# A change to a kernel

A Trainium2 kernel in Tile. Each change is traced through the code before it is run; then its result is given, and at the end why.

## The inputs

From the reference program:

~~~python
kernel_name = 'mk_macaron_d1_jaxref_r8_848dd0'
~~~

The reference program's inputs, by name, type and shape:

~~~text
L0_attn_x: float32 [8, 256, 128]
L0_attn_Wq: float32 [128, 128]
L0_attn_bq: float32 [128]
L0_attn_Wk: float32 [128, 32]
L0_attn_bk: float32 [32]
L0_attn_Wv: float32 [128, 32]
L0_attn_bv: float32 [32]
L0_attn_Wo: float32 [128, 128]
L0_attn_bo: float32 [128]
L0_ffn_Wqkv: float32 [6, 128, 3072]
L0_ffn_q_scale: float32 [6, 64]
L0_ffn_k_scale: float32 [6, 64]
L0_ffn_Wo: float32 [6, 1024, 128]
L0_ffn_ln_g: float32 [6, 128]
L0_ffn_ln_b: float32 [6, 128]
L0_ffn_W1: float32 [6, 128, 682]
L0_ffn_b1: float32 [6, 682]
L0_ffn_W2: float32 [6, 341, 128]
L0_ffn_b2: float32 [6, 128]
~~~

## The kernel

This version passes the check below. Lines that stand in the diff are not repeated here, as marked.

~~~python
# ... lines 1 to 3 stand in the diff
import concourse.tile as tile
from concourse import mybir
from concourse._compat import with_exitstack
F32 = mybir.dt.float32
F32R = mybir.dt.float32r
BF16 = mybir.dt.bfloat16
AF = mybir.ActivationFunctionType
ALU = mybir.AluOpType
AX = mybir.AxisListType
PSUM = bass.MemoryType.PSUM
B, T, D = 8, 256, 128
H, DH, W = 16, 64, 32
DEPTH = 6
DI = 341
NEG = -1e30
EPS = 1e-5
def _constants():
    f = np.float32
    half = np.arange(0, DH, 2, dtype=f)
    inv = (f(1.0) / np.power(f(10000.0), half / f(DH))).astype(f)
    t = np.arange(T, dtype=f)
    fr = (t[:, None] * inv[None, :]).astype(f)
    base = ((half + f(0.4 * DH)) / f(1.4 * DH)).astype(f)
    power = ((t - f(T // 2)) / f(W // 2)).astype(f)
    sc = np.power(base[None, :], power[:, None]).astype(f)
    iv = (f(1.0) / sc).astype(f)
    cos, sin = np.cos(fr).astype(f), np.sin(fr).astype(f)
    two = lambda a: np.concatenate([a, a], -1)
    sg = lambda a: np.concatenate([-a, a], -1)
    rope = np.stack([two(cos * sc), sg(sin * sc), two(cos * iv), sg(sin * iv)])
    rope = rope.reshape(4, 2, 128, DH).transpose(2, 0, 1, 3)
    fg = np.exp(-(np.arange(0, 8, 2, dtype=f) / f(8)) * np.log(f(10000.0))).astype(f)
    an = (t[:, None] * fg[None, :]).astype(f)
    cg, sn = np.cos(an).astype(f), np.sin(an).astype(f)
    c8 = np.repeat(cg, 2, axis=1)
    s8 = np.stack([-sn, sn], -1).reshape(T, 8)
    rg = np.stack([c8, s8]).reshape(2, 2, 128, 8).transpose(2, 0, 1, 3)
    r = np.arange(128) % W
    w = np.arange(128) // W
    key = np.arange(W)
    prev = np.where(key[None, :] >= r[:, None], 0.0, NEG)
    own = np.where(key[None, :] <= r[:, None], 0.0, NEG)
    m1 = np.concatenate([prev, own], 1)
    m0 = m1.copy()
    m0[w == 0, :W] = NEG
    lm = np.stack([m0, m1], 1)
    i = np.arange(128)
    ca = np.where(i[None, :] <= i[:, None], 0.0, NEG)
    cm = np.concatenate([np.zeros((128, 128)), ca], 1)
    cent = np.eye(128) - 1.0 / 128
    mean = np.full((128, 128), 1.0 / 128)
    return {
        "c_rope": np.ascontiguousarray(rope.reshape(128, -1), f),
        "c_rg": np.ascontiguousarray(rg.reshape(128, -1), f),
        "c_lm": np.ascontiguousarray(lm.reshape(128, -1), f),
        "c_cm": np.ascontiguousarray(cm, f),
        "c_id": np.eye(128, dtype=f),
# ... lines 61 to 84 stand in the diff
    mean = load_const("c_mean", 128)
    rope = load_const("c_rope", 4 * 2 * DH).rearrange("p (k t d) -> p k t d", k=4, t=2)
    rg = load_const("c_rg", 32).rearrange("p (k t d) -> p k t d", k=2, t=2)
    identb = const.tile([128, 128], BF16, name="identb")
# ... lines 89 to 291 stand in the diff
                            mm(orow[:, 128:256].rearrange("p (w r) -> p w r", w=4), v1, Dd[:, 5:9, dc], start=True, stop=False)
                        elif step == 1:
                            mm(orow[:, 128:160], v0, Dd[:, 4, dc], start=False, stop=True)
# ... lines 295 to 391 stand in the diff
                for e in range(2):
# ... lines 393 to 402 stand in the diff
                    V.tensor_copy(Q3[:, :, s, :], hf[:, 0:16, :])
                V.tensor_copy(Q3[:, :, 2, :], lf[:, 0:16, :])
                for j in range(4):
# ... lines 406 to 425 stand in the diff
                            gi = gb * per + i
# ... lines 427 to 447 stand in the diff
                            for kt in range(t + 1):
# ... lines 449 to 479 stand in the diff
def kernel(**inputs):
    import concourse.bacc as bacc
    from concourse.bass_utils import run_bass_kernel_spmd
    nc = bacc.Bacc("TRN2", target_bir_lowering=False, num_devices=1)
    arrays = {n: np.ascontiguousarray(inputs[n]) for n in _INS}
    arrays.update(_constants())
    aps = {n: nc.dram_tensor(n, v.shape, mybir.dt.from_np(v.dtype), kind="ExternalInput").ap() for n, v in arrays.items()}
    out = nc.dram_tensor("out", (B, T, D), F32, kind="ExternalOutput").ap()
    with tile.TileContext(nc) as tc:
        body(tc, out, aps)
    r = run_bass_kernel_spmd(nc, [arrays], core_ids=[0])
    return r.results[0]["out"]
~~~

## The check

Each version is built for the chip and then run in the instruction-level simulator with its race detector on. The run must end, and the outputs must be finite and agree with the reference within bounds. A version can fail by a data race, a semaphore race, a deadlock, NaN or inf, wrong values, a read of memory that it has not written, or a refusal by the build. The simulator fills memory that was never written with NaN and refuses most reads of bytes that still belong to an earlier tile. Tile gives a tile its slot at its first write; tiles of one tag take their slots in the order in which the code first writes them, while other ready work may be reordered; a deadlock over slots is found when the kernel is built.

## Change 1, to the kernel above

~~~diff
--- before.py
+++ after.py
@@ -1,3 +1,4 @@
+import heapq
 from contextlib import ExitStack
 import numpy as np
 import concourse.bass as bass
@@ -61,24 +62,48 @@
         "c_cent": np.ascontiguousarray(cent, f),
         "c_mean": np.ascontiguousarray(mean, f),
     }
+CFG = dict(order=1, big=3, gen=2, pw=7, wst=2, t1=5, t2=1, sq=1, QT=2, KT=2, Vt=4, e=1, p=2, PT=2, D=2, OT=2, fb=1, xs=2, wo=1, tab=2, na=0, P=16.0, tF=48.0, tL=235.0, dL=3.0, tO=48.0, tG=100.0,
+           K=dict(xs=-3.0, pjA=0.0, V0=1.3, pjB=1.95, V1=5.0, t1A=1.5, t2A=2.6, t1B=3.75, t2B=4.9, ssA=6.0, ssB=7.2, nA=8.3, nB=9.6, norm=10.1,
+                  T=19.25, S=24.35, max=28.0, sub=29.1, exp=30.4, den=31.6, Pn=32.9, tr=40.4, dma=41.7, hhA=53.65, hhB=55.0, Wo=59.8, X=61.5),
+           F=dict(cent=14.3, var=29.6, xn=33.0, gate=45.6, act=61.6, w2=77.8, res=80.3))
+class InOrder:
+    def __init__(self, tc, engine):
+        self.tc, self.engine, self.last = tc, engine, None
+    def __getattr__(self, name):
+        call = getattr(self.engine, name)
+        def issue(*args, **kw):
+            r = call(*args, **kw)
+            if self.last is not None:
+                info = mybir.DependencyInfo(mybir.DependencyClass.NoSync, mybir.DependencyReason.DATA)
+                self.tc.add_manual_dep(r.ins, self.last, info, reason="issue order")
+            self.last = r.ins.name
+            return r
+        return issue
 @with_exitstack
 def body(ctx: ExitStack, tc: tile.TileContext, out: bass.AP, a: dict, plan=None):
     nc = tc.nc
+    C = CFG
+    K = C["K"]
     pool = lambda name, bufs, **kw: ctx.enter_context(tc.tile_pool(name=name, bufs=bufs, **kw))
     const = pool("const", 1)
-    p1 = pool("p1", 1)
-    p2 = pool("p2", 2)
-    p3 = pool("p3", 3)
-    pw = pool("pw", 8)
-    ps_pj = pool("ps_pj", 2, space=PSUM)
-    ps_tr = pool("ps_tr", 1, space=PSUM)
-    ps_s = pool("ps_s", 2, space=PSUM)
-    ps_ms = pool("ps_ms", 3, space=PSUM)
-    mm = nc.tensor.matmul
-    V, S, G = nc.vector, nc.scalar, nc.gpsimd
+    sb = pool("sb", 2)
+    dram = pool("dram", 1, space=bass.MemoryType.DRAM)
+    ps_b = pool("ps_b", C["big"], space=PSUM)
+    ps_g = pool("ps_g", C["gen"], space=PSUM)
+    if C["order"]:
+        V, S, G, PE, SP = (InOrder(tc, e) for e in (nc.vector, nc.scalar, nc.gpsimd, nc.tensor, nc.sync))
+    else:
+        V, S, G, PE, SP = nc.vector, nc.scalar, nc.gpsimd, nc.tensor, nc.sync
+    mm = PE.matmul
+    def tl(shape, tag, bufs, dt=F32):
+        return sb.tile(shape, dt, tag=tag, name=tag, bufs=bufs)
+    def gen():
+        return ps_g.tile([128, 512], F32, tag="gen", name="gen")
+    def big():
+        return ps_b.tile([128, 1024], F32, tag="big", name="big")
     def load_const(name, cols):
         t = const.tile([128, cols], F32, name=name)
-        nc.sync.dma_start(t, a[name])
+        SP.dma_start(t, a[name])
         return t
     ident = load_const("c_id", 128)
     cent = load_const("c_cent", 128)
@@ -89,203 +114,252 @@
     V.tensor_copy(identb, ident)
     lmask = const.tile([128, 2, 64], BF16, name="lmask")
     cmask = const.tile([128, 256], BF16, name="cmask")
-    mst = p1.tile([128, 256], F32, tag="mst", name="mst")
-    nc.sync.dma_start(mst[:, 0:128], a["c_lm"])
+    mst = tl([128, 512], "sq", C["sq"])
+    SP.dma_start(mst[:, 0:128], a["c_lm"])
+    SP.dma_start(mst[:, 128:384], a["c_cm"])
     V.tensor_copy(lmask.rearrange("p t k -> p (t k)"), mst[:, 0:128])
-    mst = p1.tile([128, 256], F32, tag="mst", name="mst2")
-    nc.sync.dma_start(mst, a["c_cm"])
-    V.tensor_copy(cmask, mst)
+    V.tensor_copy(cmask, mst[:, 128:384])
     epsc = const.tile([128, 1], F32, name="epsc")
     V.memset(epsc, EPS)
-    XR = const.tile([128, B, T], F32, name="XR")
+    XRd = dram.tile([128, B, T], F32, name="XRd")
     X = const.tile([128, B, T + 1], F32, name="X")
     G.memset(X, 0.0)
     Ds = []
-    for i in range(3):
+    for i in range(C["D"]):
         d = const.tile([128, 9, 256], F32, name=f"D{i}")
         G.memset(d, 0.0)
         Ds.append(d)
     def split(hi, lo, src):
         S.copy(hi, src)
-        V.tensor_tensor(lo, src, hi.bitcast(F32), ALU.subtract)
+        G.tensor_tensor(lo, src, hi.bitcast(F32), ALU.subtract)
     def mm3(ps, lh, ll, rh, rl):
         mm(ps, lh, rh, start=True, stop=False)
         mm(ps, lh, rl, start=False, stop=False)
         mm(ps, ll, rh, start=False, stop=True)
-    def layernorm(src, n):
-        pc = ps_ms.tile([128, 512], F32, tag="ms", name="ln_c")
-        mm(pc[:, :n], cent, src, start=True, stop=True)
-        sq = p1.tile([128, n], F32, tag="ln_sq", name="ln_sq")
-        S.activation(sq, pc[:, :n], AF.Square)
-        mm(pc[:, n : 2 * n], mean, sq, start=True, stop=True)
-        var = pc[:, n : 2 * n]
-        r0 = p1.tile([128, n], F32, tag="ln_r", name="ln_r")
+    def ln_centre(src, n):
+        pc = gen()[:, :n]
+        mm(pc, cent, src, start=True, stop=True)
+        xc = tl([128, n], "ln_c", C["fb"])
+        S.copy(xc, pc)
+        sq = tl([128, n], "ln_s", C["fb"])
+        S.activation(sq, pc, AF.Square)
+        return xc, sq
+    def ln_scale(sq, n):
+        var = gen()[:, :n]
+        mm(var, mean, sq, start=True, stop=True)
+        r0 = tl([128, n], "ln_r", C["fb"])
         S.activation(r0, var, AF.Ln, bias=epsc)
         S.activation(r0, r0, AF.Exp, scale=-0.5)
-        t = p1.tile([128, n], F32, tag="ln_t", name="ln_t")
+        t = tl([128, n], "ln_s", C["fb"])
         V.scalar_tensor_tensor(t, var, EPS, r0, ALU.add, ALU.mult)
         G.tensor_tensor(t, t, r0, ALU.mult)
         V.scalar_tensor_tensor(t, t, 3.0, r0, ALU.subtract, ALU.mult)
-        return pc[:, :n], t
+        return t
+    def layernorm(src, n):
+        xc, sq = ln_centre(src, n)
+        return xc, ln_scale(sq, n)
     def load_qkv(l, blk):
-        st = p2.tile([128, 512], F32, tag="wst", name=f"wst{l}_{blk}")
-        nc.sync.dma_start(st, a["L0_ffn_Wqkv"][l, :, blk * 512 : (blk + 1) * 512])
-        wh = pw.tile([128, 512], F32R, tag="wh", name=f"wh{l}_{blk}")
-        wl = pw.tile([128, 512], F32R, tag="wl", name=f"wl{l}_{blk}")
-        G.tensor_copy(wh, st)
+        st = tl([128, 512], "wst", C["wst"])
+        SP.dma_start(st, a["L0_ffn_Wqkv"][l, :, blk * 512 : (blk + 1) * 512])
+        wh = tl([128, 512], "wh", C["pw"], F32R)
+        wl = tl([128, 512], "wl", C["pw"], F32R)
+        G.tensor_scalar(wh, st, 1.0, None, ALU.mult)
         G.tensor_tensor(wl, st, wh.bitcast(F32), ALU.subtract)
         return wh, wl
-    def load_small(l):
-        L = {}
-        wo = p2.tile([128, 8, 128], F32, tag="wo", name=f"wo{l}")
-        nc.sync.dma_start(wo, a["L0_ffn_Wo"][l].rearrange("(c p) d -> p c d", p=128))
-        L["wo"] = wo
-        w2 = p2.tile([128, 3, 128], F32, tag="w2", name=f"w2{l}")
+    def load_wo(l):
+        wo = tl([128, 8, 128], "wo", C["wo"])
+        SP.dma_start(wo, a["L0_ffn_Wo"][l].rearrange("(c p) d -> p c d", p=128))
+        layers[l]["wo"] = wo
+    def load_ffn(l):
+        L = layers[l]
+        w2 = tl([128, 3, 128], "w2", 1)
         G.memset(w2[64:128, 2, :], 0.0)
-        nc.sync.dma_start(w2[:, 0:2, :], a["L0_ffn_W2"][l, 0:256].rearrange("(c p) d -> p c d", p=128))
-        nc.sync.dma_start(w2[0:85, 2, :], a["L0_ffn_W2"][l, 256:341])
+        SP.dma_start(w2[:, 0:2, :], a["L0_ffn_W2"][l, 0:256].rearrange("(c p) d -> p c d", p=128))
+        SP.dma_start(w2[0:85, 2, :], a["L0_ffn_W2"][l, 256:341])
         L["w2"] = w2
-        w1 = p1.tile([128, 2, 384], F32, tag="w1s", name=f"w1s{l}")
+        w1 = tl([128, 2, 384], "w1s", 1)
         G.memset(w1[:, :, DI:384], 0.0)
-        nc.sync.dma_start(w1[:, :, 0:DI], a["L0_ffn_W1"][l].rearrange("p (g f) -> p g f", g=2))
-        cols = p2.tile([128, 10], F32, tag="cols", name=f"cols{l}")
+        SP.dma_start(w1[:, :, 0:DI], a["L0_ffn_W1"][l].rearrange("p (g f) -> p g f", g=2))
+        cols = tl([128, 10], "cols", 2)
         G.memset(cols, 0.0)
         for g in range(2):
             for c in range(3):
                 n = 128 if c < 2 else 85
                 o = g * DI + c * 128
-                nc.sync.dma_start(cols[0:n, 3 * g + c : 3 * g + c + 1], a["L0_ffn_b1"][l, o : o + n].rearrange("(p o) -> p o", o=1))
+                SP.dma_start(cols[0:n, 3 * g + c : 3 * g + c + 1], a["L0_ffn_b1"][l, o : o + n].rearrange("(p o) -> p o", o=1))
         for i, nm in enumerate(("L0_ffn_ln_g", "L0_ffn_ln_b", "L0_ffn_b2")):
-            nc.sync.dma_start(cols[:, 6 + i : 7 + i], a[nm][l].rearrange("(p o) -> p o", o=1))
+            SP.dma_start(cols[:, 6 + i : 7 + i], a[nm][l].rearrange("(p o) -> p o", o=1))
         L["cols"] = cols
-        pb = ps_ms.tile([128, 512], F32, tag="ms", name=f"pb{l}")
+        pb = gen()
         for i in range(6):
             mm(pb[:, i : i + 1], w1[:, i // 3, (i % 3) * 128 : (i % 3 + 1) * 128], cols[:, 7:8], start=True, stop=True)
-        b1 = p2.tile([128, 6], F32, tag="b1", name=f"b1{l}")
+        b1 = tl([128, 6], "b1", 2)
         V.tensor_tensor(b1, pb[:, 0:6], cols[:, 0:6], ALU.add)
         L["b1"] = b1
         w1f = w1.rearrange("p g f -> p (g f)")
         G.tensor_scalar(w1f, w1f, cols[:, 6:7], -0.5, ALU.mult, ALU.mult)
-        w1h = p2.tile([128, 6, 128], F32R, tag="w1h", name=f"w1h{l}")
-        w1l = p2.tile([128, 6, 128], F32R, tag="w1l", name=f"w1l{l}")
+        w1h = tl([128, 6, 128], "w1h", 1, F32R)
+        w1l = tl([128, 6, 128], "w1l", 1, F32R)
         w1hf = w1h.rearrange("p c f -> p (c f)")
-        G.tensor_copy(w1hf, w1f)
+        G.tensor_scalar(w1hf, w1f, 1.0, None, ALU.mult)
         G.tensor_tensor(w1l.rearrange("p c f -> p (c f)"), w1f, w1hf.bitcast(F32), ALU.subtract)
         L["w1"] = (w1h, w1l)
-        sb = p1.tile([128, 4, DH], F32, tag="scb", name=f"scb{l}")
+    def load_tab(l):
+        layers[l] = L = {}
+        sc = tl([128, 4, DH], "scb", 1)
         for i, nm in enumerate(("L0_ffn_q_scale", "L0_ffn_k_scale")):
             row = a[nm][l].rearrange("(o d) -> o d", o=1)
-            nc.sync.dma_start(sb[:, 2 * i, :], row.broadcast_to([128, DH]))
-            nc.sync.dma_start(sb[:, 2 * i + 1, 0:32], row[:, 32:64].broadcast_to([128, 32]))
-            nc.sync.dma_start(sb[:, 2 * i + 1, 32:64], row[:, 0:32].broadcast_to([128, 32]))
-        tb = p2.tile([128, 4, 2, DH], F32, tag="tab", name=f"tab{l}")
+            SP.dma_start(sc[:, 2 * i, :], row.broadcast_to([128, DH]))
+            SP.dma_start(sc[:, 2 * i + 1, 0:32], row[:, 32:64].broadcast_to([128, 32]))
+            SP.dma_start(sc[:, 2 * i + 1, 32:64], row[:, 0:32].broadcast_to([128, 32]))
+        tb = tl([128, 2, 2, 2, DH], "tab", C["tab"])
         for t in range(2):
-            G.tensor_tensor(tb[:, :, t, :], rope[:, :, t, :], sb, ALU.mult)
+            for cs in range(2):
+                G.tensor_tensor(tb[:, t, cs], rope[:, cs::2, t, :], sc[:, cs::2, :], ALU.mult)
         L["tab"] = tb
-        return L
     dcount = [0]
-    def attn_unit(l, b, o, L, xs):
-        xh, xl = xs
+    def attn_chain(u):
+        l, b, o = u["l"], u["b"], u["o"]
+        L = layers[l]
+        if o == 0:
+            yield K["xs"]
+            xh = tl([128, T], "xh", C["xs"], F32R)
+            xl = tl([128, T], "xl", C["xs"], F32R)
+            split(xh, xl, X[:, b, 0:T])
+            xs[b] = (xh, xl)
         tb = L["tab"]
-        QT = p2.tile([128, 4, T], F32, tag="QT", name="QT")
-        KT = p2.tile([128, 4, T], F32, tag="KT", name="KT")
-        Vt = p2.tile([128, 2, 512], F32, tag="Vt", name="Vt")
+        ss = tl([128, 2, 16], "ss", 2)
+        raw = []
+        for t, (tm, tv) in enumerate(((K["pjA"], K["V0"]), (K["pjB"], K["V1"]))):
+            tok = slice(t * 128, (t + 1) * 128)
+            yield tm
+            xh, xl = xs[b]
+            ps = big()
+            for kd in range(2):
+                wh, wl = L["qkv"][kd * 2 + o]
+                mm3(ps[:, kd * 512 : kd * 512 + 512], xh[:, tok], xl[:, tok], wh, wl)
+            yield K["t1" + "AB"[t]]
+            sq = tl([128, 1024], "sq", C["sq"])
+            S.activation(sq, ps, AF.Square)
+            t1 = tl([128, 1024], "t1", C["t1"])
+            t2 = tl([128, 1024], "t2", C["t2"])
+            V.tensor_tensor(t1.rearrange("p (k h d) -> p k h d", k=2, h=8), ps.rearrange("p (k h d) -> p k h d", k=2, h=8),
+                            tb[:, t, 0].rearrange("p k (o d) -> p k o d", o=1).broadcast_to([128, 2, 8, DH]), ALU.mult)
+            yield K["t2" + "AB"[t]]
+            t2v = t2.rearrange("p (k h y d) -> p k h y d", k=2, h=8, y=2)
+            psv = ps.rearrange("p (k h y d) -> p k h y d", k=2, h=8, y=2)
+            sv = tb[:, t, 1].rearrange("p k (o y d) -> p k o y d", o=1, y=2).broadcast_to([128, 2, 8, 2, 32])
+            V.tensor_tensor(t2v, psv[:, :, :, ::-1, :], sv, ALU.mult)
+            yield K["ss" + "AB"[t]]
+            V.tensor_reduce(ss[:, t, :], sq.rearrange("p (h d) -> p h d", h=16), AX.X, ALU.add)
+            G.tensor_tensor(t1, t1, t2, ALU.add)
+            raw.append(t1)
+        yield K["nA"]
+        ssf = ss.rearrange("p t h -> p (t h)")
+        V.tensor_scalar(ssf, ssf, 1e-24, None, ALU.max)
+        r0 = tl([128, 32], "r0", 2)
+        S.activation(r0, ssf, AF.Ln)
+        S.activation(r0, r0, AF.Exp, scale=-0.5)
+        yield K["nB"]
+        V.tensor_tensor(ssf, ssf, r0, ALU.mult)
+        V.tensor_tensor(ssf, ssf, r0, ALU.mult)
+        V.tensor_scalar(ssf, ssf, -0.5, 1.5, ALU.mult, ALU.add)
+        V.tensor_tensor(r0, r0, ssf, ALU.mult)
+        for t in range(2):
+            yield K["norm"] + 1.9 * t
+            t1v = raw[t].rearrange("p (h d) -> p h d", h=16)
+            rn = r0[:, t * 16 : t * 16 + 16].rearrange("p (h o) -> p h o", o=1)
+            G.tensor_tensor(t1v, t1v, rn.broadcast_to([128, 16, DH]), ALU.mult)
+        c0 = K["T"]
+        QT = tl([128, 4, T], "QT", C["QT"])
+        KT = tl([128, 4, T], "KT", C["KT"])
         for t in range(2):
             tok = slice(t * 128, (t + 1) * 128)
-            raw = []
-            ss = p3.tile([128, 16], F32, tag="ss", name="ss")
-            for kd in range(2):
-                wh, wl = L["qkv"][kd * 2 + o]
-                ps = ps_pj.tile([128, 512], F32, tag="pj", name="pj")
-                mm3(ps, xh[:, tok], xl[:, tok], wh, wl)
-                sq = p2.tile([128, 512], F32, tag="sq", name="sq")
-                S.activation(sq, ps, AF.Square)
-                V.tensor_reduce(ss[:, kd * 8 : kd * 8 + 8], sq.rearrange("p (h d) -> p h d", h=8), AX.X, ALU.add)
-                t1 = p3.tile([128, 512], F32, tag="t1", name="t1")
-                t2 = p2.tile([128, 512], F32, tag="t2", name="t2")
-                psv = ps.rearrange("p (h d) -> p h d", h=8)
-                t2v = t2.rearrange("p (h d) -> p h d", h=8)
-                ct = tb[:, 2 * kd : 2 * kd + 1, t, :]
-                st = tb[:, 2 * kd + 1 : 2 * kd + 2, t, :]
-                V.tensor_tensor(t1.rearrange("p (h d) -> p h d", h=8), psv, ct.broadcast_to([128, 8, DH]), ALU.mult)
-                V.tensor_tensor(t2v[:, :, 0:32], psv[:, :, 32:64], st[:, :, 0:32].broadcast_to([128, 8, 32]), ALU.mult)
-                V.tensor_tensor(t2v[:, :, 32:64], psv[:, :, 0:32], st[:, :, 32:64].broadcast_to([128, 8, 32]), ALU.mult)
-                G.tensor_tensor(t1, t1, t2, ALU.add)
-                raw.append(t1)
-            V.tensor_scalar(ss, ss, 1e-24, None, ALU.max)
-            r0 = p3.tile([128, 16], F32, tag="r0", name="r0")
-            S.activation(r0, ss, AF.Ln)
-            S.activation(r0, r0, AF.Exp, scale=-0.5)
-            V.tensor_tensor(ss, ss, r0, ALU.mult)
-            V.tensor_tensor(ss, ss, r0, ALU.mult)
-            V.tensor_scalar(ss, ss, -0.5, 1.5, ALU.mult, ALU.add)
-            V.tensor_tensor(r0, r0, ss, ALU.mult)
             for kd, dst in ((0, QT), (1, KT)):
-                t1 = raw[kd]
-                t1v = t1.rearrange("p (h d) -> p h d", h=8)
-                rn = r0[:, kd * 8 : kd * 8 + 8].rearrange("p (h o) -> p h o", o=1)
-                G.tensor_tensor(t1v, t1v, rn.broadcast_to([128, 8, DH]), ALU.mult)
-                pt = ps_tr.tile([128, 512], F32, tag="tr", name="pt")
+                yield c0
+                c0 += 0.44
+                pt = gen()
                 for c in range(4):
-                    nc.tensor.transpose(pt[:, c * 128 : (c + 1) * 128], t1[:, c * 128 : (c + 1) * 128], ident)
+                    PE.transpose(pt[:, c * 128 : (c + 1) * 128], raw[t][:, kd * 512 + c * 128 : kd * 512 + (c + 1) * 128], ident)
                 S.copy(dst[:, :, tok], pt.rearrange("p (c t) -> p c t", c=4))
-            wh, wl = L["qkv"][4 + o]
-            ps = ps_pj.tile([128, 512], F32, tag="pj", name="pjv")
-            mm3(ps, xh[:, tok], xl[:, tok], wh, wl)
-            S.copy(Vt[:, t, :], ps)
-        PT = p2.tile([128, 2, 2, 2, 4, 32], F32, tag="PT", name="PT")
-        for par in range(2):
-            ps = ps_s.tile([128, 512], F32, tag="s", name="s")
+        s0 = K["S"]
+        yield s0
+        ps = big()
+        for y in range(2):
+            yield s0 + 1.7 * y
+            pb = ps[:, y * 512 : y * 512 + 512]
             for t in range(2):
-                mm(ps[:, t * 256 : (t + 1) * 256].rearrange("p (h k) -> p h k", h=4), identb,
+                mm(pb[:, t * 256 : (t + 1) * 256].rearrange("p (h k) -> p h k", h=4), identb,
                    lmask[:, t : t + 1, :].broadcast_to([128, 4, 64]), start=(t == 0), stop=False)
-            rows = slice(par * 64, par * 64 + 64)
+            rows = slice(y * 64, y * 64 + 64)
             for t in range(2):
                 for hp in range(4):
                     for w in range(4):
                         q0 = t * 128 + w * 32
-                        c0 = t * 256 + hp * 64
-                        n = 64
-                        if q0 == 0:
-                            n = 32
-                        mm(ps[w * 32 : w * 32 + 32, c0 + 64 - n : c0 + 64], QT[rows, hp, q0 : q0 + 32],
+                        k0 = t * 256 + hp * 64
+                        n = 32 if q0 == 0 else 64
+                        mm(pb[w * 32 : w * 32 + 32, k0 + 64 - n : k0 + 64], QT[rows, hp, q0 : q0 + 32],
                            KT[rows, hp, q0 + 32 - n : q0 + 32], start=False, stop=(t == 1 and hp == 3))
-            psv = ps.rearrange("p (c k) -> p c k", k=64)
-            m = p3.tile([128, 8, 1], F32, tag="mx", name="mx")
-            V.tensor_reduce(m.rearrange("p c o -> p (c o)"), psv, AX.X, ALU.max)
-            e = p2.tile([128, 8, 64], F32, tag="e", name="e")
-            V.tensor_tensor(e, psv, m.broadcast_to([128, 8, 64]), ALU.subtract)
-            p = p3.tile([128, 8, 64], F32, tag="p", name="p")
-            S.activation(p, e, AF.Exp, scale=8.0)
-            den = p3.tile([128, 8, 1], F32, tag="den", name="den")
-            V.tensor_reduce(den.rearrange("p c o -> p (c o)"), p, AX.X, ALU.add)
-            V.reciprocal(den, den)
-            G.tensor_tensor(p, p, den.broadcast_to([128, 8, 64]), ALU.mult)
-            for t in range(2):
-                V.transpose(PT[:, :, t, par, :, :].rearrange("p a h r -> p h a r"),
-                            p[:, t * 4 : t * 4 + 4, :].rearrange("p h (a k) -> p h a k", a=2))
+        yield K["max"]
+        psv = ps.rearrange("p (c k) -> p c k", k=64)
+        m = tl([128, 16, 1], "mx", 2)
+        V.tensor_reduce(m.rearrange("p c o -> p (c o)"), psv, AX.X, ALU.max)
+        p = tl([128, 16, 64], "p", C["p"])
+        den = tl([128, 16, 1], "den", 2)
+        na = C["na"]
+        yield K["sub"]
+        if na:
+            nm = tl([128, 16, 1], "nm", 2)
+            V.tensor_scalar(nm, m, -8.0, None, ALU.mult)
+            for i in range(na):
+                S.activation(p[:, i, :], psv[:, i, :], AF.Exp, scale=8.0, bias=nm[:, i, :], accum_out=den[:, i, :])
+        if na < 16:
+            n = 16 - na
+            e = tl([128, 16, 64], "e", C["e"])
+            V.tensor_tensor(e[:, na:], psv[:, na:], m[:, na:].broadcast_to([128, n, 64]), ALU.subtract)
+            yield K["exp"]
+            S.activation(p[:, na:], e[:, na:], AF.Exp, scale=8.0)
+            yield K["den"]
+            V.tensor_reduce(den[:, na:].rearrange("p c o -> p (c o)"), p[:, na:], AX.X, ALU.add)
+        else:
+            yield K["den"]
+        V.reciprocal(den, den)
+        yield K["Pn"]
+        G.tensor_tensor(p, p, den.broadcast_to([128, 16, 64]), ALU.mult)
+        yield K["tr"]
+        PT = tl([128, 2, 2, 2, 4, 32], "PT", C["PT"])
+        for y in range(2):
+            V.transpose(PT[:, :, y].rearrange("p a t h r -> p (t h) a r"),
+                        p[:, y * 8 : y * 8 + 8, :].rearrange("p c (a k) -> p c a k", a=2))
+        yield K["dma"]
         Dd = Ds[dcount[0] % len(Ds)]
         dcount[0] += 1
-        PTf = PT.rearrange("p a t y h r -> p a t (y h r)")
+        PTf = PT.rearrange("p a y t h r -> p a y t (h r)")
+        Dv = Dd.rearrange("p w (y z) -> p y w z", y=2)
         for w in range(4):
             r = slice(w * 32, w * 32 + 32)
-            d4 = Dd[r, w : w + 6 : 5, :]
-            nc.sync.dma_start(d4, PTf[r, 1, :, :])
+            for y in range(2):
+                SP.dma_start(Dv[r, y, w : w + 6 : 5, :], PTf[r, 1, y])
             if w:
                 q = slice(w * 32 - 32, w * 32)
-                nc.sync.dma_start(Dd[q, w : w + 6 : 5, :], PTf[r, 0, :, :])
+                for y in range(2):
+                    SP.dma_start(Dv[q, y, w : w + 6 : 5, :], PTf[r, 0, y])
             else:
-                nc.sync.dma_start(Dd[96:128, 4, :], PTf[r, 0, 1, :])
-        OT = p2.tile([128, 4, T], F32, tag="OT", name="OT")
+                SP.dma_start(Dv[96:128, :, 4, :], PTf[r, 0, :, 1, :])
+        OT = None
         for hh in range(2):
-            po = ps_ms.tile([128, 512], F32, tag="ms", name="po")
+            yield K["hh" + "AB"[hh]]
+            if OT is None:
+                Vt = u["Vt"]
+                OT = tl([128, 4, T], "OT", C["OT"])
+            po = gen()
             for i in range(2):
                 hp = hh * 2 + i
                 for step in range(3):
-                    for par in range(2):
-                        h = hp * 2 + par
-                        orow = po[par * 64 : par * 64 + 64, i * 256 : i * 256 + 256]
-                        dc = slice(par * 128 + hp * 32, par * 128 + hp * 32 + 32)
+                    for y in range(2):
+                        h = hp * 2 + y
+                        orow = po[y * 64 : y * 64 + 64, i * 256 : i * 256 + 256]
+                        dc = slice(y * 128 + hp * 32, y * 128 + hp * 32 + 32)
                         v0 = Vt[:, 0, h * 64 : h * 64 + 64]
                         v1 = Vt[:, 1, h * 64 : h * 64 + 64]
                         if step == 0:
@@ -295,97 +369,165 @@
                         else:
                             mm(orow[:, 0:128].rearrange("p (w r) -> p w r", w=4), v0, Dd[:, 0:4, dc], start=True, stop=True)
             S.copy(OT[:, hh * 2 : hh * 2 + 2, :].rearrange("p c t -> p (c t)"), po)
-        py = ps_ms.tile([128, 512], F32, tag="ms", name="py")
+        yield K["Wo"]
+        py = gen()
         for hp in range(4):
             mm(py[:, :T], L["wo"][:, o * 4 + hp, :], OT[:, hp, :], start=(hp == 0), stop=(hp == 3))
+        yield K["X"]
         V.tensor_tensor(X[0:64, b, 0:T], X[0:64, b, 0:T], py[0:64, :T], ALU.add)
         V.tensor_tensor(X[64:128, b, 1 : T + 1], X[64:128, b, 1 : T + 1], py[64:128, :T], ALU.add)
-    def ffn_unit(l, b, L):
-        src = X[:, b, 0:T]
-        pc, r = layernorm(src, T)
-        xn = p1.tile([128, T], F32, tag="xn", name="xn")
-        V.tensor_tensor(xn, pc, r, ALU.mult)
-        xh = p1.tile([128, T], F32R, tag="fxh", name="fxh")
-        xl = p1.tile([128, T], F32R, tag="fxl", name="fxl")
+    def v_chain(u):
+        l, b, o = u["l"], u["b"], u["o"]
+        yield K["V0"]
+        Vt = u["Vt"] = tl([128, 2, 512], "Vt", C["Vt"])
+        for t in range(2):
+            if t:
+                yield K["V1"]
+            xh, xl = xs[b]
+            wh, wl = layers[l]["qkv"][4 + o]
+            pv = gen()
+            mm3(pv, xh[:, t * 128 : t * 128 + 128], xl[:, t * 128 : t * 128 + 128], wh, wl)
+            S.copy(Vt[:, t, :], pv)
+    def ffn_chain(l, b):
+        P = C["P"]
+        L = layers[l]
+        n = 2 * T
+        F = C["F"]
+        yield F["cent"]
+        xc, sq = ln_centre(X[:, b : b + 2, 0:T], n)
+        yield F["var"]
+        r = ln_scale(sq, n)
+        yield F["xn"]
+        xn = tl([128, n], "ln_r", C["fb"])
+        G.tensor_tensor(xn, xc, r, ALU.mult)
+        xh = tl([128, n], "fxh", C["fb"], F32R)
+        xl = tl([128, n], "fxl", C["fb"], F32R)
         split(xh, xl, xn)
+        yield F["gate"]
         w1h, w1l = L["w1"]
         b1 = L["b1"]
-        g = p1.tile([128, 3, T], F32, tag="g", name="g")
-        h = p2.tile([128, 3, T], F32, tag="h", name="h")
-        pg = ps_ms.tile([128, 512], F32, tag="ms", name="pg")
-        pm = ps_ms.tile([128, 512], F32, tag="ms", name="pm")
-        pa = ps_ms.tile([128, 512], F32, tag="ms", name="pa")
-        gate = [pg[:, 0:T], pg[:, T : 2 * T], pm[:, 0:T]]
-        act = [pm[:, T : 2 * T], pa[:, 0:T], pa[:, T : 2 * T]]
+        g = tl([128, 3, n], "g", C["fb"])
+        h = tl([128, 3, n], "h", C["fb"])
+        gb = big()
+        gate = [gb[:, 0:512], gb[:, 512:1024], gen()]
         for c in range(3):
-            mm3(gate[c], w1h[:, 3 + c, :], w1l[:, 3 + c, :], xh, xl)
+            mm(gate[c], w1h[:, 3 + c, :], xh, start=True, stop=False)
+            mm(gate[c], w1h[:, 3 + c, :], xl, start=False, stop=False)
         for c in range(3):
-            mm3(act[c], w1h[:, c, :], w1l[:, c, :], xh, xl)
+            mm(gate[c], w1l[:, 3 + c, :], xh, start=False, stop=True)
         for c in range(3):
-            S.activation(g[:, c, :], gate[c], AF.Gelu, bias=b1[:, 3 + c : 4 + c])
+            lastg = S.activation(g[:, c, :], gate[c], AF.Gelu, bias=b1[:, 3 + c : 4 + c])
+        pre = S.preload_act_table_set("natural_log_exp_and_others")
+        if not C["order"]:
+            tc.add_manual_dep(pre.ins, lastg.ins.name, mybir.DependencyInfo(mybir.DependencyClass.NoSync, mybir.DependencyReason.DATA), reason="table set after gelu")
         for c in range(3):
-            V.scalar_tensor_tensor(h[:, c, :], act[c], b1[:, c : c + 1], g[:, c, :], ALU.add, ALU.mult)
-        py = ps_ms.tile([128, 512], F32, tag="ms", name="fy")
+            yield F["act"] + c * 0.8
+            act = gen()
+            mm3(act, w1h[:, c, :], w1l[:, c, :], xh, xl)
+            V.scalar_tensor_tensor(h[:, c, :], act, b1[:, c : c + 1], g[:, c, :], ALU.add, ALU.mult)
+        yield F["w2"]
+        py = gen()
         for c in range(3):
-            mm(py[:, :T], L["w2"][:, c, :], h[:, c, :], start=(c == 0), stop=(c == 2))
+            mm(py, L["w2"][:, c, :], h[:, c, :], start=(c == 0), stop=(c == 2))
+        yield F["res"]
         b2 = L["cols"][:, 8:9]
-        V.scalar_tensor_tensor(X[0:64, b, 0:T], py[0:64, :T], b2[0:64], X[0:64, b, 0:T], ALU.add, ALU.add)
-        V.scalar_tensor_tensor(X[64:128, b, 1 : T + 1], py[64:128, :T], b2[64:128], X[64:128, b, 1 : T + 1], ALU.add, ALU.add)
+        pyv = py.rearrange("p (b t) -> p b t", b=2)
+        for r0, sh in ((0, 0), (64, 1)):
+            xv = X[r0 : r0 + 64, b : b + 2, sh : sh + T]
+            V.scalar_tensor_tensor(xv, pyv[r0 : r0 + 64], b2[r0 : r0 + 64], xv, ALU.add, ALU.add)
+    def run(chains):
+        heap = []
+        for i, (t, g) in enumerate(chains):
+            heap.append((t, i, t, g))
+        heapq.heapify(heap)
+        while heap:
+            _, i, t, g = heapq.heappop(heap)
+            try:
+                heapq.heappush(heap, (t + next(g), i, t, g))
+            except StopIteration:
+                pass
+    layers = {}
+    xs = {}
     def ffn_block(depth):
-        for b in range(B):
-            pc, r = layernorm(XR[:, b, :], T)
-            V.scalar_tensor_tensor(X[0:64, b, 0:T], pc[0:64], -0.5, r[0:64], ALU.mult, ALU.mult)
-            V.scalar_tensor_tensor(X[64:128, b, 1 : T + 1], pc[64:128], -0.5, r[64:128], ALU.mult, ALU.mult)
-        for l in range(depth):
-            L = load_small(l)
-            L["qkv"] = [load_qkv(l, k) for k in range(6)]
-            for b in range(B):
-                xh = p2.tile([128, T], F32R, tag="xh", name="xh")
-                xl = p2.tile([128, T], F32R, tag="xl", name="xl")
-                split(xh, xl, X[:, b, 0:T])
-                for o in range(2):
-                    attn_unit(l, b, o, L, (xh, xl))
-                ffn_unit(l, b, L)
-        for b in range(B):
-            V.scalar_tensor_tensor(XR[0:64, b, :], X[0:64, b, 0:T], 0.5, XR[0:64, b, :], ALU.mult, ALU.add)
-            V.scalar_tensor_tensor(XR[64:128, b, :], X[64:128, b, 1 : T + 1], 0.5, XR[64:128, b, :], ALU.mult, ALU.add)
+        for b in range(0, B, 2):
+            xr = tl([128, 2 * T], "fxh", C["fb"])
+            SP.dma_start(xr.rearrange("p (b t) -> p b t", b=2), XRd[:, b : b + 2, :])
+            pc, r = layernorm(xr, 2 * T)
+            pcv = pc.rearrange("p (b t) -> p b t", b=2)
+            rv = r.rearrange("p (b t) -> p b t", b=2)
+            for r0, sh in ((0, 0), (64, 1)):
+                q = slice(r0, r0 + 64)
+                V.scalar_tensor_tensor(X[q, b : b + 2, sh : sh + T], pcv[q], -0.5, rv[q], ALU.mult, ALU.mult)
+        P = C["P"]
+        def load(l, step):
+            load_tab(l)
+            layers[l]["qkv"] = [None] * 6
+            for i, k in enumerate((0, 2, 4, 1, 3, 5)):
+                yield step * (i + 1)
+                layers[l]["qkv"][k] = load_qkv(l, k)
+        def late(l):
+            yield C["tO"]
+            load_wo(l)
+            yield C["tG"]
+            load_ffn(l)
+        units = [dict(l=l, b=b, o=o) for l in range(depth) for b in range(B) for o in range(2)]
+        chains = [(-9.0, load(0, 0.1))]
+        for i, u in enumerate(units):
+            chains.append((i * P, attn_chain(u)))
+            chains.append((i * P, v_chain(u)))
+            if i % 4 == 3:
+                chains.append((i * P + C["tF"], ffn_chain(u["l"], u["b"] - 1)))
+            if i % 16 == 0:
+                chains.append((i * P, late(u["l"])))
+            if i % 16 == 0 and u["l"] + 1 < depth:
+                chains.append((i * P + C["tL"], load(u["l"] + 1, C["dL"])))
+        run(chains)
+        for b in range(0, B, 2):
+            xr = tl([128, 2, T], "fxh", C["fb"])
+            SP.dma_start(xr, XRd[:, b : b + 2, :])
+            for r0, sh in ((0, 0), (64, 1)):
+                q = slice(r0, r0 + 64)
+                V.scalar_tensor_tensor(xr[q], X[q, b : b + 2, sh : sh + T], 0.5, xr[q], ALU.mult, ALU.add)
+            SP.dma_start(XRd[:, b : b + 2, :], xr)
     def gqa_block():
-        wst = p2.tile([128, 192], F32, tag="xin", name="gw")
-        bst = p1.tile([128, 192], F32, tag="fxh", name="gb")
+        wst = tl([128, 192], "xin", 2, F32)
+        bst = tl([128, 192], "fxh", C["fb"], F32)
         for nm, o, n in (("q", 0, 128), ("k", 128, 32), ("v", 160, 32)):
-            nc.sync.dma_start(wst[:, o : o + n], a["L0_attn_W" + nm])
-            nc.sync.dma_start(bst[:, o : o + n], a["L0_attn_b" + nm].rearrange("(o d) -> o d", o=1).broadcast_to([128, n]))
-        wo = p1.tile([128, 128], F32, tag="gwo", name="gwo")
-        nc.sync.dma_start(wo, a["L0_attn_Wo"])
-        bo = p1.tile([128, 1], F32, tag="gbo", name="gbo")
-        nc.sync.dma_start(bo, a["L0_attn_bo"].rearrange("(p o) -> p o", o=1))
-        wh = p1.tile([128, 192], F32R, tag="g", name="gwh")
-        wl = p1.tile([128, 192], F32R, tag="gwl", name="gwl")
+            SP.dma_start(wst[:, o : o + n], a["L0_attn_W" + nm])
+            SP.dma_start(bst[:, o : o + n], a["L0_attn_b" + nm].rearrange("(o d) -> o d", o=1).broadcast_to([128, n]))
+        wo = tl([128, 128], "gwo", 1, F32)
+        SP.dma_start(wo, a["L0_attn_Wo"])
+        bo = tl([128, 1], "gbo", 1, F32)
+        SP.dma_start(bo, a["L0_attn_bo"].rearrange("(p o) -> p o", o=1))
+        wh = tl([128, 192], "g", C["fb"], F32R)
+        wl = tl([128, 192], "gwl", 1, F32R)
         split(wh, wl, wst)
-        Q3 = pw.tile([128, 16, 4, 8], F32, tag="wh", name="Q3")
-        K3 = pw.tile([128, 4, 4, 4, 8], F32, tag="wh", name="K3")
-        Vx = p2.tile([128, 2, 4, 128], F32, tag="PT", name="Vx")
+        Q3 = tl([128, 16, 4, 8], "wh", C["pw"], F32)
+        K3 = tl([128, 4, 4, 4, 8], "wh", C["pw"], F32)
+        Vx = tl([128, 2, 4, 128], "PT", C["PT"], F32)
         for tt in (Q3, K3, Vx):
             G.memset(tt, 0.0)
         isq = float(1.0 / np.sqrt(np.float32(8)))
         for b in range(B):
-            pc, r = layernorm(XR[:, b, :], T)
-            xn = p1.tile([128, T], F32, tag="xn", name="gxn")
+            xr = tl([128, T], "h", C["fb"])
+            SP.dma_start(xr, XRd[:, b, :])
+            pc, r = layernorm(xr, T)
+            xn = tl([128, T], "ln_r", C["fb"], F32)
             V.scalar_tensor_tensor(xn, pc, -0.5, r, ALU.mult, ALU.mult)
-            xh = p2.tile([128, T], F32R, tag="xh", name="gxh")
-            xl = p2.tile([128, T], F32R, tag="xl", name="gxl")
+            xh = tl([128, T], "xh", C["xs"], F32R)
+            xl = tl([128, T], "xl", C["xs"], F32R)
             split(xh, xl, xn)
-            QT = p2.tile([128, 4, T], F32R, tag="QT", name="gQT")
-            KT = p2.tile([128, 4, T], F32R, tag="KT", name="gKT")
+            QT = tl([128, 4, T], "QT", C["QT"], F32R)
+            KT = tl([128, 4, T], "KT", C["KT"], F32R)
             for t in range(2):
                 tok = slice(t * 128, (t + 1) * 128)
-                ps = ps_pj.tile([128, 512], F32, tag="pj", name="gpj")
+                ps = gen()
                 mm3(ps[:, :192], xh[:, tok], xl[:, tok], wh, wl)
-                qkv = p2.tile([128, 192], F32, tag="gq", name="gq")
+                qkv = tl([128, 192], "gq", 2, F32)
                 V.tensor_tensor(qkv, ps[:, :192], bst, ALU.add)
                 qk = qkv[:, 0:160].rearrange("p (h i e) -> p h i e", h=20, e=2)
-                t1 = p1.tile([128, 20, 4, 2], F32, tag="gt1", name="gt1")
-                t2 = p1.tile([128, 20, 4, 2], F32, tag="gt2", name="gt2")
+                t1 = tl([128, 20, 4, 2], "gt1", 1, F32)
+                t2 = tl([128, 20, 4, 2], "gt2", 1, F32)
                 cg = rg[:, 0:1, t, :].broadcast_to([128, 20, 8])
                 sg = rg[:, 1:2, t, :].rearrange("p o (i e) -> p o i e", e=2)
                 V.tensor_tensor(t1.rearrange("p h i e -> p h (i e)"), qkv[:, 0:160].rearrange("p (h d) -> p h d", h=20), cg, ALU.mult)
@@ -393,10 +535,10 @@
                     V.tensor_tensor(t2[:, :, :, e], qk[:, :, :, 1 - e], sg[:, :, :, e].broadcast_to([128, 20, 4]), ALU.mult)
                 t1f = t1.rearrange("p h i e -> p h (i e)")
                 V.tensor_tensor(t1f, t1f, t2.rearrange("p h i e -> p h (i e)"), ALU.add)
-                hh = p1.tile([128, 20, 8], F32R, tag="ghh", name="ghh")
+                hh = tl([128, 20, 8], "ghh", 1, F32R)
                 V.tensor_copy(hh, t1f)
                 hf = hh.bitcast(F32)
-                ll = p1.tile([128, 20, 8], F32R, tag="gll", name="gll")
+                ll = tl([128, 20, 8], "gll", 1, F32R)
                 V.tensor_tensor(ll, t1f, hf, ALU.subtract)
                 lf = ll.bitcast(F32)
                 for s in range(2):
@@ -406,20 +548,20 @@
                     for s, z in ((0, hf), (1, lf), (2, hf)):
                         V.tensor_copy(K3[:, :, j, s, :], z[:, 16:20, :])
                 for src, dst in ((Q3.rearrange("p h s d -> p (h s d)"), QT), (K3.rearrange("p g j s d -> p (g j s d)"), KT)):
-                    pt = ps_tr.tile([128, 512], F32, tag="tr", name="gpt")
+                    pt = gen()
                     for c in range(4):
-                        nc.tensor.transpose(pt[:, c * 128 : (c + 1) * 128], src[:, c * 128 : (c + 1) * 128], ident)
+                        PE.transpose(pt[:, c * 128 : (c + 1) * 128], src[:, c * 128 : (c + 1) * 128], ident)
                     S.copy(dst[:, :, tok], pt.rearrange("p (c t) -> p c t", c=4))
                 for j in range(4):
                     V.tensor_copy(Vx[:, t, :, j * 40 : j * 40 + 8], qkv[:, 160:192].rearrange("p (g d) -> p g d", g=4))
-            po = ps_ms.tile([128, 512], F32, tag="ms", name="gpo")
+            po = big()
             for t in range(2):
                 n = 128 * (t + 1)
                 per = 512 // n
                 for j in range(4):
                     rows = slice(j * 32, j * 32 + 32)
                     for gb in range(4 // per):
-                        ps = ps_s.tile([128, 512], F32, tag="s", name="gs")
+                        ps = gen()
                         cmv = cmask[:, 256 - n : 256].rearrange("p (o k) -> p o k", o=1)
                         mm(ps.rearrange("p (h k) -> p h k", h=per), identb, cmv.broadcast_to([128, per, n]), start=True, stop=False)
                         for i in range(per):
@@ -427,21 +569,21 @@
                             mm(ps[:, i * n : (i + 1) * n], QT[rows, gi, t * 128 : t * 128 + 128], KT[rows, gi, 0:n],
                                start=False, stop=(i == per - 1))
                         psv = ps.rearrange("p (c k) -> p c k", k=n)
-                        m = p3.tile([128, per, 1], F32, tag="mx", name="gm")
+                        m = tl([128, per, 1], "mx", 2, F32)
                         V.tensor_reduce(m.rearrange("p c o -> p (c o)"), psv, AX.X, ALU.max)
-                        e = p2.tile([128, per, n], F32, tag="e", name="ge")
+                        e = tl([128, per, n], "e", C["e"], F32)
                         V.tensor_tensor(e, psv, m.broadcast_to([128, per, n]), ALU.subtract)
-                        p = p3.tile([128, per, n], F32, tag="p", name="gp")
+                        p = tl([128, per, n], "p", C["p"], F32)
                         S.activation(p, e, AF.Exp, scale=isq)
-                        den = p3.tile([128, per, 1], F32, tag="den", name="gd")
+                        den = tl([128, per, 1], "den", 2, F32)
                         V.tensor_reduce(den.rearrange("p c o -> p (c o)"), p, AX.X, ALU.add)
                         V.reciprocal(den, den)
                         G.tensor_tensor(p, p, den.broadcast_to([128, per, n]), ALU.mult)
                         pf = p.rearrange("p c k -> p (c k)")
-                        pt = ps_tr.tile([128, 512], F32, tag="tr", name="gpt2")
+                        pt = gen()
                         for c in range(4):
-                            nc.tensor.transpose(pt[:, c * 128 : (c + 1) * 128], pf[:, c * 128 : (c + 1) * 128], ident)
-                        PT = p3.tile([128, 512], F32, tag="t1", name="gPT")
+                            PE.transpose(pt[:, c * 128 : (c + 1) * 128], pf[:, c * 128 : (c + 1) * 128], ident)
+                        PT = tl([128, 512], "t1", C["t1"], F32)
                         S.copy(PT, pt)
                         for i in range(per):
                             gi = gb * per + i
@@ -449,31 +591,36 @@
                                 mm(po[gi * 32 : gi * 32 + 32, t * 128 : t * 128 + 128], Vx[:, kt, gi, j * 32 : j * 32 + 32],
                                    PT[:, i * n + kt * 128 : i * n + kt * 128 + 128],
                                    start=(j == 0 and kt == 0), stop=(j == 3 and kt == t))
-            OT = p1.tile([128, T], F32, tag="ln_sq", name="gOT")
+            OT = tl([128, T], "ln_s", C["fb"], F32)
             S.copy(OT, po[:, :T])
-            py = ps_ms.tile([128, 512], F32, tag="ms", name="gpy")
+            py = gen()
             mm(py[:, :T], wo, OT, start=True, stop=True)
-            V.scalar_tensor_tensor(XR[:, b, :], py[:, :T], bo, XR[:, b, :], ALU.add, ALU.add)
+            V.scalar_tensor_tensor(xr, py[:, :T], bo, xr, ALU.add, ALU.add)
+            SP.dma_start(XRd[:, b, :], xr)
     xin = a["L0_attn_x"].rearrange("b (t p) d -> p b t d", p=128)
     for b in range(B):
-        st = p2.tile([128, 2, 128], F32, tag="xin", name="xin")
-        nc.sync.dma_start(st, xin[:, b])
-        pt = ps_tr.tile([128, 512], F32, tag="tr", name="xt")
+        st = tl([128, 2, 128], "xin", 2)
+        SP.dma_start(st, xin[:, b])
+        pt = gen()
         for t in range(2):
-            nc.tensor.transpose(pt[:, t * 128 : (t + 1) * 128], st[:, t, :], ident)
-        S.copy(XR[:, b, :], pt[:, :T])
+            PE.transpose(pt[:, t * 128 : (t + 1) * 128], st[:, t, :], ident)
+        st = tl([128, T], "xin", 2)
+        S.copy(st, pt[:, :T])
+        SP.dma_start(XRd[:, b, :], st)
     for step in (plan or ("f6", "g", "f6")):
         if step == "g":
             gqa_block()
         else:
             ffn_block(int(step[1:]))
     for b in range(B):
-        pt = ps_tr.tile([128, 512], F32, tag="tr", name="ot")
+        st = tl([128, T], "xin", 2)
+        SP.dma_start(st, XRd[:, b, :])
+        pt = gen()
         for t in range(2):
-            nc.tensor.transpose(pt[:, t * 128 : (t + 1) * 128], XR[:, b, t * 128 : (t + 1) * 128], ident)
-        st = p2.tile([128, 2, 128], F32, tag="xin", name="xout")
+            PE.transpose(pt[:, t * 128 : (t + 1) * 128], st[:, t * 128 : (t + 1) * 128], ident)
+        st = tl([128, 2, 128], "xin", 2)
         S.copy(st.rearrange("p t d -> p (t d)"), pt[:, :T])
-        nc.sync.dma_start(out[b].rearrange("(t p) d -> p t d", p=128), st)
+        SP.dma_start(out[b].rearrange("(t p) d -> p t d", p=128), st)
 _INS = ["L0_attn_x", "L0_attn_Wq", "L0_attn_bq", "L0_attn_Wk", "L0_attn_bk", "L0_attn_Wv", "L0_attn_bv", "L0_attn_Wo",
         "L0_attn_bo", "L0_ffn_Wqkv", "L0_ffn_q_scale", "L0_ffn_k_scale", "L0_ffn_Wo", "L0_ffn_ln_g", "L0_ffn_ln_b",
         "L0_ffn_W1", "L0_ffn_b1", "L0_ffn_W2", "L0_ffn_b2"]
~~~

### Trace

1. The diff in order.
 - Head: `heapq`, `CFG`, and `InOrder`, which chains each engine's instructions in trace order with NoSync edges.
 - Pools: `sb`, a DRAM pool, `ps_b` (3 tiles of two banks) and `ps_g` (2 of one bank).
 - Constants: `mst` under tag `sq`, `XRd` in DRAM, two `D` buffers.
 - `split`, `ln_centre`, `ln_scale`: subtract on GpSimd, centred copy in SBUF.
 - Loads split into `load_tab`, `load_wo`, `load_ffn`; `w2`, `w1s`, `w1h`, `w1l`, `wo` have one slot.
 - `attn_unit` becomes `attn_chain` and `v_chain`; `ffn_unit` becomes `ffn_chain` over two batches; `run` interleaves them.
 - `gqa_block` and the ends: new tags, residual through `XRd`.

2. PSUM: 3 × 2 + 2 × 1 = 8 banks. That is all 8 banks the Trainium skill gives per partition. Each `mm` into `big` names one 512-column half, so no matmul crosses a bank.

3. SBUF bytes per partition.
 - Constants: 3 × 512 + 2048 + 128 + 256 + 256 + 512 + 32 + 8224 + 18432 = 31424.
 - Tags: sq 4096, t1 20480, t2 4096, wst 4096, wh and wl 28672, ln_c/s/r 6144, wo 4096, w2 1536, w1s 3072, w1h and w1l 6144, scb 1024, tab 4096, xh and xl 4096, QT and KT 16384, Vt 16384, p 8192, e 4096, PT 8192, OT 8192, fxh and fxl 4096, g and h 12288.
 - GQA and ends: xin 2048, gwo 512, gwl 768, gq 1536, four of 640 = 2560. These and the line above make 176896.
 - Small tags padded: about 992.
 - Total 209312, against about 208 KiB. It fits by about 3,500.

4. Engine legality. `G.tensor_tensor(lo, src, hi.bitcast(F32), ...)` takes `X`, `xn` or `wst`, all SBUF; `G.tensor_tensor(xn, xc, r, ...)` uses the copy `xc`, not PSUM. `V.scalar_tensor_tensor(t, var, EPS, r0, ...)` has a single PSUM input. The reversed view `psv[:, :, :, ::-1, :]` merges k and h to 16, then y, then d: three free dims. How the builder takes `preload_act_table_set` is not printed.

5. How `run` orders code. The popped key is `t + next(g)`, with `t` kept as the chain's start, so a yield is an offset from the start. A smaller yield after a larger one runs at once: `pjB` 1.95 runs just after `ssA` 6.0. Unit 0 therefore emits pjA at 0, t1A at 1.5, t2A at 2.6, ssA and all of pjB..t2B at 6.0. `xs` at −3 runs when the chain is first popped, before `pjA`, and `v_chain` reads `xs[b]` at 1.3, after it is set.

6. With `order=1` every engine follows this trace order. Can a tag's new tile be first written before an older tile's last read is emitted, with every slot full? Attention tags:
 - `t1`: two tiles per unit, at 1.5 and 6.0, last reads about 19.7 and 20.6; the next unit adds one at 17.5. Three are live, of 5.
 - `Vt`: written at 1.3, read up to 55; later ones come at 17.3, 33.3, 49.3, 65.3. Four live, 4 slots.
 - `big`: projection 0–2.6 and 6.0, scores 24.35–29.1, which is 8.35–13.1 within the next unit. Never above 3.
 - `xh`: 32 apart, used for about 22. `D`: written 41.7, read at 55, reused 32 later.

7. `gen`, two slots. Persistent holders are the Wo `py`, 59.8–61.5 (11.8–13.5 modulo 16), and the FFN `py`, 77.8–80.3 from a start at 16i+48 (13.8–16.3). They do not overlap, and other uses finish in their own step, such as the next FFN's `pc` at 14.3. Two suffice.

8. Weights across layers. Layer 1's `load` starts at 235 and loads at 238, 241, ..., 253. Seven `wh` slots: layer 0's even-half blocks are last read near 230, the odd half near 246. The loads at 241, 244 and 247 need those three even-half slots, and 250 and 253 need slots read out by 246. Closed by `"wh", C["pw"]` with pw=7. `wo` for layer 1 comes at 256 + 48 = 304; unit 15's Wo is at 240 + 59.8 = 299.8, just before.

9. `late` then does `yield C["tG"]; load_ffn(l)`. For layer 1 that is 256 + 100 = 356. Layer 0's last FFN belongs to unit 15 and starts at 240 + 48 = 288. Its acts are at 349.6, 350.4 and 351.2, its w2 at 288 + 77.8 = 365.8, its res at 368.3. So `w1h` and `w1l` are free at 356. Is `w2`?

10. `w2 = tl([128, 3, 128], "w2", 1)` has one slot. At 356 the first write of layer 1's w2 is `G.memset(w2[64:128, 2, :], 0.0)`. The old tile is still due a read at 365.8: `mm(py, L["w2"][:, c, :], h[:, c, :], ...)`, since `ffn_chain` took `L = layers[l]` for layer 0. The memset must wait for that read.

11. Could the old read overtake and free the slot? PE is an `InOrder`. Inside the same `load_ffn`, at 356, PE is given `mm(pb[:, i : i + 1], w1[...], cols[:, 7:8], ...)`. It reads `w1`, written by `G.memset(w1[:, :, DI:384], 0.0)`, which follows the w2 memset in GpSimd's chain. So: w2 memset waits for the old w2 matmul; that matmul is chained behind the pb matmuls; these need the w1 memset; that is chained behind the w2 memset. The cycle closes. SP likewise stands behind its w2 load. `cols` and `b1` have two slots, so only w2 is caught.

12. Among the remaining FFN tags: `h` is written from 45.6 and read at 77.8, the next at 109.6; `g` and `fxh` end at 63.2, before the next chain's 109.6 and 97. GQA reuses tags only after the FFN run has emitted all its reads, so none of these adds a cycle.

13. Weighing: space and banks fit, and the printed operands look legal. The one-slot `w2` forms a wait cycle at the first layer change, on every schedule because the engine chains fix it. The forecast is a deadlock over slots, found at build time.

Verdict before the run: it deadlocks (chance of passing: 6 in 100).

### Result

The version deadlocked.

~~~text
DeadlockException: Deadlock detected!
Tile w2_5074 (needed by I-5076, InstDMACopy from kernel.py::75) is waiting for a slot of tag 'w2' (without tag= or offset=, a tile's tag is its name) of pool 'sb' (bufs=1); all of that tag's slots are held by w2_1354.
If the tiles on a line above must be live at the same time, raise bufs= for their tag or give some of them another tag.
  line 635, in kernel: with tile.TileContext(nc) as tc:
~~~

## Trying a fix

Steps 9 to 11 found this fault. Waiting `w2_5074` is layer 1's tile, asked for at 356; `w2_1354`, holding the only slot, is layer 0's, read until 365.8. `I-5076` is the waiting DMA copy. `load_ffn` must follow that read yet precede layer 1's first gate.

~~~diff
--- before.py
+++ after.py
@@ -63,5 +63,5 @@
         "c_mean": np.ascontiguousarray(mean, f),
     }
-CFG = dict(order=1, big=3, gen=2, pw=7, wst=2, t1=5, t2=1, sq=1, QT=2, KT=2, Vt=4, e=1, p=2, PT=2, D=2, OT=2, fb=1, xs=2, wo=1, tab=2, na=0, P=16.0, tF=48.0, tL=235.0, dL=3.0, tO=48.0, tG=100.0,
+CFG = dict(order=1, big=3, gen=2, pw=7, wst=2, t1=5, t2=1, sq=1, QT=2, KT=2, Vt=4, e=1, p=2, PT=2, D=2, OT=2, fb=1, xs=2, wo=1, tab=2, na=0, P=16.0, tF=48.0, tL=235.0, dL=3.0, tO=48.0, tG=120.0,
            K=dict(xs=-3.0, pjA=0.0, V0=1.3, pjB=1.95, V1=5.0, t1A=1.5, t2A=2.6, t1B=3.75, t2B=4.9, ssA=6.0, ssB=7.2, nA=8.3, nB=9.6, norm=10.1,
                   T=19.25, S=24.35, max=28.0, sub=29.1, exp=30.4, den=31.6, Pn=32.9, tr=40.4, dma=41.7, hhA=53.65, hhB=55.0, Wo=59.8, X=61.5),
~~~

With `tG=120.0` layer 1's load comes at 376, after the last w2 read at 365.8, and before its first gate at 352 + 45.6 = 397.6. In layer 0 it comes at 120, before 141.6. Later layers repeat this 256 apart. No space is added, and `pb` falls at 8 modulo 16, where no `gen` tile persists. A numerical or dependency fault hidden by the failed build remains the main risk, but a pass is likely. Chance of passing: 83 in 100.

The patched version passed the check.

The pass confirms that requesting layer 1's `w2` after the old reads closes the fault; it was not run on a chip. The patch cures it and keeps one slot and the engine chains. It gives up lead: code positions from load to first gate fall from 41.6 to 21.6. "`load_ffn` must follow that read" holds only while `w2` has one slot; two would need 1536 of the about 3,500 bytes left, which was not run.

## Why change 1 failed

The deciding rule, from the code and the message: a one-slot tag whose next first write stands in the code ahead of the old tile's last read deadlocks when the fixed issue order of the engines, with the data dependencies, makes that read wait for that write. Before the change `w2` came from `p2`, a pool of two, no `InOrder` chains tied the engines, and `load_small` for a layer stood in the code after the previous layer's last `ffn_unit`.

On a chip. The build stops while the instructions are being ordered, so no program exists and nothing reaches a chip.

The trace in hindsight. Steps 9 to 11 decided it: 356 against 365.8, one slot, fixed engine order.

Step 10's "the first write of layer 1's w2 is `G.memset`" is true of the code order, and that memset needs the same slot, but the message's waiting writer is an `InstDMACopy`, which the code issues on SP. Step 11's ring through GpSimd follows from the chains; its brief "SP likewise stands behind its w2 load" is the path that fits the message.

Step 12 is false in "`h` is written from 45.6" and "the next at 109.6": `h` is first written by the `act` step, at 61.6, and next at 125.6; its read at 77.8 still comes between.

The result settles step 9's question about `w2`. Step 4's `preload_act_table_set` doubt rested on an unprinted builder rule; the patched version keeps that call and passed.

To carry over. When a kernel pins each engine to its code order and software-pipelines across layers, compare, for each one-slot tag, the code time of the next layer's first write with the old tile's last read, then follow the engine chains between them.
